# A change to a kernel

A Trainium2 kernel in Tile. Each change is traced through the code before it is run; then its result is given, and at the end why.

## The inputs

From the reference program:

~~~python
kernel_name = 'mk_xattn_ffn_d2_seqx_r4_4afe63'
~~~

The reference program's inputs, by name, type and shape:

~~~text
x: float32 [16, 128, 512]
ctx_1024: float32 [16, 128, 256]
fside_BxSx2_0: float32 [16, 128, 2]
L0_xattn_Wq: float32 [512, 2048]
L0_xattn_Wk: float32 [256, 2048]
L0_xattn_Wv: float32 [256, 2048]
L0_xattn_Wo: float32 [2048, 512]
L0_xattn_gq: float32 [128]
L0_xattn_gk: float32 [128]
L0_ffn_W1: float32 [1024, 512]
L0_ffn_b1: float32 [1024]
L0_ffn_W2: float32 [1024, 1024]
L0_ffn_b2: float32 [1024]
L0_ffn_W3: float32 [512, 1024]
L0_ffn_b3: float32 [512]
L1_xattn_Wq: float32 [512, 512]
L1_xattn_Wkv: float32 [256, 1024]
L1_xattn_Wout: float32 [512, 512]
L1_xattn_bout: float32 [512]
L1_ffn_W_q: float32 [512, 128]
L1_ffn_keys: float32 [2, 64, 64]
L1_ffn_down_embed: float32 [1024, 512]
L1_ffn_up_embed: float32 [1024, 512]
L1_ffn_gate_w: float32 [512, 2048]
L1_ffn_up_w: float32 [512, 2048]
L1_ffn_down_w: float32 [2048, 512]
~~~

## The kernel

This version passes the check below. Parts that the changes do not touch are left out, as marked.

~~~python
# ... lines 1 to 5 stand in the diff
from concourse import mybir
from concourse.masks import make_identity
from concourse._compat import with_exitstack
F32 = mybir.dt.float32
F32R = mybir.dt.float32r
I32 = mybir.dt.int32
U32 = mybir.dt.uint32
AF = mybir.ActivationFunctionType
ALU = mybir.AluOpType
AX = mybir.AxisListType
TC = dict(schedule_with_timeline_sim=True)
P = 128
NT = 16
# ... lines 19 to 24 stand in the diff
    def step(self):
        if not self.done:
            try:
                next(self.gen)
            except StopIteration as e:
                self.value, self.done = e.value, True
    def result(self):
        while not self.done:
            self.step()
        return self.value
def weave(a, b):
    out, k = [], 0
    for i, e in enumerate(a):
        out.append(e)
        while k < len(b) and (k + 1) * len(a) <= (i + 1) * len(b) + len(a) - len(b):
            out.append(b[k])
            k += 1
    return out + b[k:]
@with_exitstack
def block_kernel(ctx: ExitStack, tc: tile.TileContext, A: dict, phases="ABCD"):
    nc = tc.nc
    const = ctx.enter_context(tc.tile_pool(name="const", bufs=1))
    xp = ctx.enter_context(tc.tile_pool(name="xp", bufs=1))
    big = ctx.enter_context(tc.tile_pool(name="big", bufs=8))
    wp = ctx.enter_context(tc.tile_pool(name="wp", bufs=40))
    rawp = ctx.enter_context(tc.tile_pool(name="rawp", bufs=2))
    wkp = ctx.enter_context(tc.tile_pool(name="wkp", bufs=10))
    sm = ctx.enter_context(tc.tile_pool(name="sm", bufs=3))
    psp = ctx.enter_context(tc.tile_pool(name="psp", bufs=8, space=bass.MemoryType.PSUM))
    drp = ctx.enter_context(tc.tile_pool(name="drp", bufs=1, space=bass.MemoryType.DRAM))
    def wk(name, dt=F32):
        return wkp.tile([P, 512], dt, tag="wk", name=name)
    def ps(name):
        return psp.tile([P, 512], F32, tag="ps", name=name)
    def heads(t, n=4):
# ... lines 60 to 112 stand in the diff
            for m in range(8):
                order.append((("B", blk, "w1", m), A["w1"][m]))
                if blk == 0:
                    order += [(("B", "w2", m, u), A["w2"][m, u]) for u in range(2)]
            order += [(("B", blk, "w3", m), A["w3"][m]) for m in range(8)]
    if "C" in phases:
        order += [(("C", "k", c), A["lwkv"][c, 0]) for c in range(2)]
        order += [(("C", "v", c), A["lwkv"][c, 1]) for c in range(2)]
        order += [(("C", "q", c), A["lwq"][c]) for c in range(4)]
        order += [(("C", "o", c), A["lwo"][c]) for c in range(4)]
    if "D" in phases:
        order.append((("D", "pq"), A["pwq"]))
        for m in range(16):
            order += [(("D", nm, m), A[nm][m]) for nm in ("gw", "uw", "dw")]
    index = {k: i for i, (k, _) in enumerate(order)}
    held = {}
    cursor = [0, -1]
# ... lines 130 to 144 stand in the diff
        i = index[key]
        while cursor[0] <= i:
            emit_load()
        cursor[1] = max(cursor[1], i)
        return held[key]
    fence = [index[("C", "o", 3)] if "C" in phases else len(order)]
    def prefetch(ahead):
        if cursor[0] < len(order) and cursor[0] <= min(cursor[1] + ahead, fence[0]):
            emit_load()
    def mm3(out, pairs, start=True, stop=True):
        for i, (lh, ll, rh, rl) in enumerate(pairs):
            nc.tensor.matmul(out, lh, rh, start=start and i == 0, stop=False)
            nc.tensor.matmul(out, lh, rl, start=False, stop=False)
        for i, (lh, ll, rh, rl) in enumerate(pairs):
            nc.tensor.matmul(out, ll, rh, start=False, stop=stop and i == len(pairs) - 1)
    def mm3_steps(out, pairs):
        seq = [(lh, r) for lh, ll, rh, rl in pairs for r in (rh, rl)] + [(ll, rh) for lh, ll, rh, rl in pairs]
        for i, (l, r) in enumerate(seq):
            nc.tensor.matmul(out, l, r, start=i == 0, stop=i == len(seq) - 1)
            yield
    def split(dhi, dlo, src):
        nc.scalar.copy(dhi, src)
        nc.vector.tensor_tensor(dlo, src, dhi, ALU.subtract)
    def rsqrt(shape, v, name):
        r = sm.tile(shape, F32, tag="rs_r", name=f"r_{name}")
        nc.scalar.activation(r, v, AF.Ln)
        nc.scalar.activation(r, r, AF.Exp, scale=-0.5)
        u = sm.tile(shape, F32, tag="rs_u", name=f"u_{name}")
        nc.vector.tensor_tensor(u, r, r, ALU.mult)
        nc.vector.tensor_tensor(u, u, v, ALU.mult)
        nc.vector.tensor_scalar(u, u, -0.5, 1.5, ALU.mult, ALU.add)
        o = sm.tile(shape, F32, tag="rs_o", name=f"o_{name}")
        nc.vector.tensor_tensor(o, r, u, ALU.mult)
        return o
    def layernorm(blk, name, spill=None):
        mv = sm.tile([P, 4, 2], F32, tag="ln_mv", name=f"mv_{name}")
        for t in range(4):
            st = sm.tile([P, 6], F32, tag="ln_st", name=f"st_{name}{t}")
            nc.vector.bn_stats(st, xs[blk * 4 + t])
            nc.vector.bn_aggr(mv[:, t, :], st)
            yield
        v = sm.tile([P, 4], F32, tag="ln_v", name=f"v_{name}")
        nc.vector.tensor_scalar(v, mv[:, :, 1], EPS, None, ALU.add)
        rstd = rsqrt([P, 4], v, f"ln_{name}")
        yield
        hi = big.tile([P, 4, 512], F32R, tag="big", name=f"xh_{name}")
        lo = big.tile([P, 4, 512], F32R, tag="big", name=f"xl_{name}")
        xn = {}
        for t in range(5):
            if t < 4:
                xn[t] = wk(f"xn_{name}{t}")
                nc.vector.tensor_scalar(
                    xn[t], xs[blk * 4 + t], mv[:, t, 0:1], rstd[:, t : t + 1], ALU.subtract, ALU.mult
                )
                if spill is not None:
                    nc.sync.dma_start(out=spill[blk * 4 + t], in_=xn[t])
                yield
            if t > 0:
                src, sl = xn.pop(t - 1), blk_sl(t - 1)
                tp = ps(f"xT_{name}{t}")
                for c in range(4):
                    nc.tensor.transpose(tp[:, blk_sl(c)], src[:, blk_sl(c)], ident)
                split(hi[:, :, sl], lo[:, :, sl], heads(tp))
                yield
        return hi, lo
# ... lines 210 to 219 stand in the diff
    named = {}
    def start_job(key, gen):
        j = Job(gen)
        named[key] = j
        jobs.append(j)
    experts_due = []
    ex_steps = [0]
    def expert_step():
        while experts_due and experts_due[0].done:
            experts_due.pop(0)
        if experts_due:
            experts_due[0].step()
            ex_steps[0] -= 1
    def got(*key):
        return named[key].result()
    def tick():
        while jobs and jobs[0].done:
            jobs.pop(0)
        if jobs:
            jobs[0].step()
    def rows4(pair, sl, n=4):
        hi, lo = pair
        return [(hi[:, c, sl], lo[:, c, sl]) for c in range(n)]
    def ctx2(ct, sl):
        return [(ct[:, c, sl], ct[:, 2 + c, sl]) for c in range(2)]
    if "D" in phases:
        xn_dram = drp.tile([NT, P, D], F32, name="xn_dram")
        ix_dram = drp.tile([8, P, 16], I32, name="ix_dram")
        wt_dram = drp.tile([8, P, 16], F32, name="wt_dram")
# ... lines 249 to 293 stand in the diff
                nc.tensor.transpose(tk[:, blk_sl(hh)], k_sb[:, blk_sl(hh)], ident)
            kT = wk(f"kT{n}")
            nc.scalar.activation(kT, tk, AF.Copy, scale=gs[:, 0:1])
            tq = ps(f"tq{n}")
            for hh in range(4):
                nc.tensor.transpose(tq[:, blk_sl(hh)], q_sb[:, blk_sl(hh)], ident)
            qT = wk(f"qT{n}")
            nc.vector.tensor_copy(qT, tq)
            yield
            s = ps(f"s{n}")
            for hh in range(4):
                nc.tensor.matmul(s[:, blk_sl(hh)], qT[:, blk_sl(hh)], kT[:, blk_sl(hh)], start=True, stop=True)
            mx = sm.tile([P, 4], F32, tag="mx", name=f"mx{n}")
            nc.vector.tensor_reduce(mx, heads(s), AX.X, ALU.max)
            nb = sm.tile([P, 4], F32, tag="nb", name=f"nb{n}")
            nc.vector.scalar_tensor_tensor(nb, mx, -1.0, rq, ALU.mult, ALU.mult)
# ... lines 310 to 320 left out
            tp = ps(f"tp{n}")
            for hh in range(4):
                nc.tensor.transpose(tp[:, blk_sl(hh)], pr[:, blk_sl(hh)], ident)
            pT = wk(f"pT{n}")
            nc.vector.tensor_copy(pT, tp)
            yield
            o = ps(f"o{n}")
            for hh in range(4):
                nc.tensor.matmul(o[:, blk_sl(hh)], v_sb[:, blk_sl(hh)], pT[:, blk_sl(hh)], start=True, stop=True)
            oh = wk(f"oh{n}", F32R)
            ol = wk(f"ol{n}", F32R)
            split(oh, ol, o)
            yield
            y = ps(f"y{n}")
            mm3(y, [(oh[:, blk_sl(hh)], ol[:, blk_sl(hh)]) + wt for hh, wt in enumerate(w("wo", 4))])
            nc.vector.tensor_tensor(xs[i], y, xs[i], ALU.add)
# ... lines 337 to 377 stand in the diff
            r = wk(f"r{n}")
            nc.scalar.activation(r, src, AF.Relu, bias=bias)
            nc.vector.tensor_copy(dhi, r)
            nc.vector.tensor_tensor(dlo, r, dhi, ALU.subtract)
        st = {}
        def h1_seg(blk, m):
            if m == 0:
                st["h1h", blk] = [big.tile([P, 4, 512], F32R, tag="big", name=f"h1h{blk}{u}") for u in range(2)]
                st["h1l", blk] = [big.tile([P, 4, 512], F32R, tag="big", name=f"h1l{blk}{u}") for u in range(2)]
            xh, xl = got("xB", blk)
            wh, wl = W("B", blk, "w1", m)
            p1 = ps(f"p1{blk}{m}")
            mm3(p1, [(wh[:, blk_sl(c)], wl[:, blk_sl(c)], xh[:, c, :], xl[:, c, :]) for c in range(4)])
            u, v = divmod(m, 4)
            relu_split(st["h1h", blk][u][:, v, :], st["h1l", blk][u][:, v, :], p1, b1[:, m : m + 1], f"1_{blk}{m}")
            if m == 4:
                for t in range(4):
                    xt = xs[blk * 4 + t]
# ... lines 396 to 401 stand in the diff
            for c in range(8):
                wh, wl = W("B", "w2", m, c // 4)
                cs = blk_sl(c % 4)
                pairs.append((wh[:, cs], wl[:, cs], st["h1h", blk][c // 4][:, c % 4, :], st["h1l", blk][c // 4][:, c % 4, :]))
            mm3(p2, pairs)
            h2h = wk(f"h2h{blk}{m}", F32R)
            h2l = wk(f"h2l{blk}{m}", F32R)
            relu_split(h2h, h2l, p2, b2[:, m : m + 1], f"2_{blk}{m}")
            st["h2", blk, m] = (h2h, h2l)
        def w3_seg(blk, m):
            if m == 0:
                st["acc", blk] = [ps(f"acc{blk}{t}") for t in range(4)]
            w3 = W("B", blk, "w3", m)
            h2h, h2l = st.pop(("h2", blk, m))
            for t in range(4):
                mm3(st["acc", blk][t], [(h2h[:, blk_sl(t)], h2l[:, blk_sl(t)]) + w3], start=m == 0, stop=m == 7)
            if m == 7:
                for t in range(4):
                    xt = xs[blk * 4 + t]
                    nc.vector.tensor_tensor(xt, st["acc", blk][t], xt, ALU.add)
        segs, tail = [begin], []
        for blk in range(4):
            segs += weave([lambda blk=blk, m=m: h1_seg(blk, m) for m in range(8)], tail)
            segs.append(lambda blk=blk: h2_seg(blk, 0))
            for m in range(1, 8):
# ... lines 427 to 450 stand in the diff
            t2 = wk(f"t2{n}")
            for t, tab in ((t1, cos_t), (t2, sin_t)):
                eng.tensor_tensor(
                    v4(t), v4(src), tab[:, i, :].unsqueeze(1).unsqueeze(3).to_broadcast([P, 32, 8, 2]), ALU.mult
                )
            o = wk(f"ro{n}")
            eng.tensor_tensor(v4(o)[:, :, :, 0], v4(t1)[:, :, :, 0], v4(t2)[:, :, :, 1], ALU.subtract)
            eng.tensor_tensor(v4(o)[:, :, :, 1], v4(t1)[:, :, :, 1], v4(t2)[:, :, :, 0], ALU.add)
            return o
        st = {}
        def k_seg(i):
            blk, t = divmod(i, 4)
            pk = ps(f"ck_{i}")
            mm3(pk, [a + W("C", "k", c) for c, a in enumerate(ctx2(got("ctC", blk), blk_sl(t)))])
            ks = wk(f"cks_{i}")
            nc.scalar.copy(ks, pk)
            st["ks", i] = ks
        def q_seg(i):
            blk, t = divmod(i, 4)
            pq = ps(f"cq_{i}")
            st["pq", i] = pq
            yield from mm3_steps(pq, [a + W("C", "q", c) for c, a in enumerate(rows4(got("xC", blk), blk_sl(t)))])
# ... lines 473 to 476 left out
        def v_seg(i):
            blk, t = divmod(i, 4)
            pv = ps(f"cv_{i}")
# ... lines 480 to 483 left out
        def t_seg(i):
            kr, qr = st.pop(("kr", i)), st.pop(("qr", i))
            tk = ps(f"ctk_{i}")
            for c in range(4):
                nc.tensor.transpose(tk[:, blk_sl(c)], kr[:, blk_sl(c)], ident)
            kk = big.tile([P, 2, 4, 2, P], F32R, tag="big", name=f"kk_{i}")
            for e, mk in ((0, ke), (1, ko)):
                nc.scalar.activation(kk[:, 0, :, e, :], heads(tk), AF.Copy, scale=mk)
                nc.vector.scalar_tensor_tensor(
                    kk[:, 1, :, e, :], heads(tk), mk, kk[:, 0, :, e, :], ALU.mult, ALU.subtract
                )
            tq = ps(f"ctq_{i}")
            for c in range(4):
                nc.tensor.transpose(tq[:, blk_sl(c)], qr[:, blk_sl(c)], ident)
            qh = wp.tile([P, 512], F32R, tag="w", name=f"qh_{i}")
            ql = wp.tile([P, 512], F32R, tag="w", name=f"ql_{i}")
            split(qh, ql, tq)
# ... lines 501 to 510 stand in the diff
                for z, (a, b) in enumerate(((qh, kh), (qh, kl), (ql, kh))):
                    for r in range(4):
                        rr = slice(32 * r, 32 * r + 32)
                        nc.tensor.matmul(
                            sb[r][:, c2 * 256 : c2 * 256 + 256],
                            a[rr, blk_sl(2 * u + c2)],
                            b[rr, 2 * u + c2].rearrange("p e k -> p (e k)"),
                            start=z == 0,
                            stop=z == 2,
                            tile_position=(32 * r, 0),
                        )
                    if 3 * c2 + z >= 2 * u:
                        next(fill, None)
            for _ in fill:
                pass
            st["s", i, u] = sb
# ... lines 527 to 544 left out
        def pt_seg(i, u):
            pT = []
            for r in range(4):
                pr, _ = st.pop(("p", i, u, r))
# ... lines 549 to 558 left out
        def av_seg(i, u):
# ... lines 560 to 563 left out
            for c2 in range(2):
                c = 2 * u + c2
                for e in range(2):
                    for r in range(4):
                        o0 = c * P + 32 * r
                        nc.tensor.matmul(
                            o[32 * r : 32 * r + 32, blk_sl(c)],
                            vmask[i % 2][e][:, o0 : o0 + 32],
                            pT[r][:, c2 * 256 + e * P : c2 * 256 + e * P + P],
# ... lines 573 to 579 left out
                split(oh, ol, o)
                st["oo", i] = oh, ol
        def out_seg(i):
            oh, ol = st.pop(("oo", i))
            y = ps(f"cy_{i}")
            yield from mm3_steps(y, [(oh[:, blk_sl(c)], ol[:, blk_sl(c)]) + W("C", "o", c) for c in range(4)])
# ... lines 586 to 594 stand in the diff
        do(rope_seg, 0)
        do(v_seg, 0)
        do(k_seg, 1)
# ... lines 598 to 604 stand in the diff
            do(norm, i, 0, 0)
            do(exp_seg, i, 0, 2)
            do(pt_seg, i - 1, 1)
            do(norm, i, 0, 1)
# ... lines 609 to 621 stand in the diff
            do(norm, i, 1, 0)
            do(norm, i, 1, 1)
# ... lines 624 to 634 stand in the diff
            if ("xD", b) not in named:
# ... lines 636 to 647 stand in the diff
            wh, wl = W("D", "pq")
            pq = ps(f"dq{b}")
            mm3(pq, [(wh[:, blk_sl(c)], wl[:, blk_sl(c)], xh[:, c, :], xl[:, c, :]) for c in range(4)])
            qT = wk(f"dqT{b}")
            nc.scalar.copy(qT, pq)
            st["qT", b] = qT
        def route_seg(b):
# ... lines 655 to 657 left out
            rt = ps(f"drt{b}")
            qT = st.pop(("qT", b))
            for t in range(4):
                nc.tensor.matmul(rt[:, blk_sl(t)], qT[:, blk_sl(t)], st["keys"][:, b // 2, :], start=True, stop=True)
# ... lines 662 to 670 left out
        def route(q):
# ... lines 672 to 675 left out
            it = wk(f"dit{q}", I32).rearrange("p (z j k) -> p z j k", z=8, j=8)
# ... lines 677 to 679 left out
            pk = un[:, 0]
# ... lines 681 to 740 left out
        def experts(i):
# ... lines 742 to 756 left out
            yield
            for n in range(16):
                if n + AHEAD < 16:
                    gather(n + AHEAD)
                r = rows.pop(n)
                if n < 8:
                    nc.vector.tensor_tensor_reduce(
                        r, r, xn, 1.0, 0.0, ALU.mult, ALU.add, ew[:, n : n + 1]
                    )
                    if n == 7:
                        nc.scalar.activation(cc, ew, AF.Silu)
                        nc.vector.tensor_tensor(cc, cc, wtn[:, i % 8, :], ALU.mult)
                else:
                    nc.vector.scalar_tensor_tensor(
# ... lines 771 to 788 stand in the diff
            nc.vector.tensor_tensor(ml, mid, mh, ALU.subtract)
            st["mid", g, b, m] = (mh, ml)
        def dn_seg(g, b, m):
            if m == 0:
                st["acc", g, b] = [ps(f"dacc{g}{b}{t}") for t in range(4)]
            dw = W("D", "dw", GS * g + m)
            mh, ml = st.pop(("mid", g, b, m))
            if m == GS - 1 and g == NG - 1:
                while experts_due:
                    expert_step()
            for t in range(4):
                mm3(st["acc", g, b][t], [(mh[:, blk_sl(t)], ml[:, blk_sl(t)]) + dw], start=m == 0, stop=m == GS - 1)
                if m == GS - 1:
                    i = b * 4 + t
                    nc.vector.tensor_tensor(xs[i], st["acc", g, b][t], xs[i], ALU.add)
                    if g == NG - 1:
                        nc.sync.dma_start(out=A["out"][i], in_=xs[i])
        segs = [begin]
        prev = None
        for g in range(NG):
            for b in range(4):
# ... lines 810 to 818 stand in the diff
        return segs, [lambda k=prev: dn_seg(*k)]
    ahead = {"A": 8, "B": 8, "C": 8, "D": 3}
    segs, tail = [], []
# ... lines 822 to 829 stand in the diff
    owed = 0.0
    for k, (s_, ph) in enumerate(segs):
        s_()
        tick()
        if experts_due:
            owed += ex_steps[0] / max(len(segs) - k - 12, 1)
            while owed >= 1:
                expert_step()
                owed -= 1
        prefetch(ahead[ph])
    if "D" not in phases:
        for i in range(NT):
            nc.sync.dma_start(out=A["out"][i], in_=xs[i])
def layout(inputs):
    f = {k: np.asarray(v) for k, v in inputs.items()}
# ... lines 845 to 872 left out
    cst = np.zeros((P, 16), np.float32)
# ... lines 874 to 891 left out
~~~

## The check

Each version is built for the chip and then run in the instruction-level simulator with its race detector on. The run must end, and the outputs must be finite and agree with the reference within bounds. A version can fail by a data race, a semaphore race, a deadlock, NaN or inf, wrong values, a read of memory that it has not written, or a refusal by the build. The simulator fills memory that was never written with NaN and refuses most reads of bytes that still belong to an earlier tile. Tile gives a tile its slot at its first write; tiles of one tag take their slots in the order in which the code first writes them, while other ready work may be reordered; a deadlock over slots is found when the kernel is built.

## Change 1, to the kernel above

~~~diff
--- before.py
+++ after.py
@@ -1,5 +1,5 @@
 import math
-from contextlib import ExitStack
+from contextlib import ExitStack, contextmanager
 import numpy as np
 import concourse.bass as bass
 import concourse.tile as tile
@@ -19,6 +19,8 @@
 NTOK = 2048
 D = 512
 EPS = 1e-5
+B_TAIL = 5
+WEAVE = {"A": 1, "B": 7, "C": 6, "D": 5}
 class Job:
     def __init__(self, gen):
         self.gen, self.value, self.done = gen, None, False
@@ -60,53 +62,83 @@
         return t.rearrange("p (h d) -> p h d", h=n)
     def blk_sl(h):
         return slice(h * P, (h + 1) * P)
-    cst = const.tile([P, 16], F32, name="cst")
-    nc.sync.dma_start(out=cst, in_=A["cst"])
-    ke, ko = cst[:, 0:1], cst[:, 1:2]
+    nc.scalar.preload_act_table_set("natural_log_exp_and_others")
     ident = const.tile([P, P], F32, name="ident")
     make_identity(nc, ident)
+    cst = const.tile([P, 16], F32, name="cst")
+    ke, ko = cst[:, 0:1], cst[:, 1:2]
     cos_t = const.tile([P, NT, 8], F32, name="cos_t")
     sin_t = const.tile([P, NT, 8], F32, name="sin_t")
-    if "C" in phases:
+    def rotary_tables():
+        load(cst, A["cst"])
         fs = sm.tile([P, NT, 2], F32, tag="fs", bufs=1, name="fs")
-        nc.sync.dma_start(out=fs, in_=A["fside"])
-        ang = wk("ang")[:, : NT * 8]
-        av = ang.rearrange("p (i a f) -> p i a f", a=2, f=4)
+        load(fs, A["fside"])
+        ve = nc.gpsimd
+        rot = wk("rot")
+        r, n, z, p = (rot[:, blk_sl(j)] for j in range(4))
+        rv = r.rearrange("p (i a f) -> p i a f", a=2, f=4)
         for f in range(4):
-            nc.vector.tensor_scalar(av[:, :, :, f], fs, float(np.float32(10000.0) ** np.float32(-f / 4)), None, ALU.mult)
-        MAGIC = 12582912.0
-        C1, C2 = 6.28125, float(np.float32(2 * math.pi - 6.28125))
-        C3 = 2 * math.pi - 6.28125 - C2
-        HALF_PI = math.pi / 2
-        LIM = float(np.nextafter(np.float32(math.pi), np.float32(0)))
-        for dst, quarter, off in ((sin_t, 0.0, 0.0), (cos_t, 0.25, HALF_PI)):
-            n = wk("turns")[:, : NT * 8]
-            nc.vector.tensor_scalar(n, ang, 1.0 / (2 * math.pi), quarter, ALU.mult, ALU.add)
-            nc.vector.tensor_scalar(n, n, MAGIC, None, ALU.add)
-            nc.vector.tensor_scalar(n, n, -MAGIC, None, ALU.add)
-            r = wk("angr")[:, : NT * 8]
-            nc.vector.scalar_tensor_tensor(r, n, -C1, ang, ALU.mult, ALU.add)
-            nc.vector.scalar_tensor_tensor(r, n, -C2, r, ALU.mult, ALU.add)
-            nc.vector.scalar_tensor_tensor(r, n, -C3, r, ALU.mult, ALU.add)
-            nc.vector.tensor_scalar(r, r, off, LIM, ALU.add, ALU.min)
-            nc.vector.tensor_scalar(r, r, -LIM, None, ALU.max)
-            sin_inst = nc.scalar.activation(dst.rearrange("p i a -> p (i a)"), r, AF.Sin)
-        with tc.issue_after(sin_inst.ins):
-            nc.scalar.preload_act_table_set("natural_log_exp_and_others")
-    else:
-        nc.scalar.preload_act_table_set("natural_log_exp_and_others")
+            ve.tensor_scalar(rv[:, :, :, f], fs, 0.5 * float(np.float32(10000.0) ** np.float32(-f / 4)), None, ALU.mult)
+        yield
+        magic = 12582912.0
+        ve.tensor_scalar(n, r, 1.0 / math.pi, magic, ALU.mult, ALU.add)
+        ve.tensor_scalar(n, n, -magic, None, ALU.add)
+        c1 = 3.140625
+        c2 = float(np.float32(math.pi - c1))
+        for c in (c1, c2, math.pi - c1 - c2):
+            ve.scalar_tensor_tensor(r, n, -c, r, ALU.mult, ALU.add)
+        ve.tensor_tensor(z, r, r, ALU.mult)
+        yield
+        s_, c_ = (t.rearrange("p i a -> p (i a)") for t in (sin_t, cos_t))
+        for dst, first in ((s_, 3), (c_, 2)):
+            ks = range(first + 12, first - 2, -2)
+            for j, k in enumerate(ks):
+                coef = (-1.0) ** (k // 2) / math.factorial(k)
+                if j == 0:
+                    ve.tensor_scalar(dst, z, coef, None, ALU.mult)
+                else:
+                    ve.scalar_tensor_tensor(dst, dst, coef, z, ALU.add, ALU.mult)
+            yield
+        ve.scalar_tensor_tensor(s_, s_, 1.0, r, ALU.add, ALU.mult)
+        ve.tensor_scalar(c_, c_, 1.0, None, ALU.add)
+        ve.scalar_tensor_tensor(p, s_, -2.0, s_, ALU.mult, ALU.mult)
+        ve.scalar_tensor_tensor(s_, s_, 2.0, c_, ALU.mult, ALU.mult)
+        ve.tensor_scalar(c_, p, 1.0, None, ALU.add)
+    first_loads = []
+    def load(dst, src, first=False):
+        if first:
+            first_loads.append(tc.keep_in_program_order(nc.sync.dma_start(out=dst, in_=src)))
+        elif first_loads:
+            with tc.issue_after(first_loads[-1].ins):
+                nc.sync.dma_start(out=dst, in_=src)
+        else:
+            nc.sync.dma_start(out=dst, in_=src)
+    @contextmanager
+    def in_order():
+        done, last = {id(i) for i in nc.cur_bb.bb.instructions}, {}
+        yield
+        for i in nc.cur_bb.bb.instructions:
+            if id(i) in done:
+                continue
+            if i.engine in last:
+                tc.add_manual_dep(
+                    i, last[i.engine],
+                    mybir.DependencyInfo(mybir.DependencyClass.NoSync, mybir.DependencyReason.DATA),
+                    reason="in_order",
+                )
+            last[i.engine] = i.name
     xs = [xp.tile([P, D], F32, name=f"x{i}") for i in range(NT)]
     x_loaded = [0]
     def load_x(upto):
         while x_loaded[0] < upto:
             i = x_loaded[0]
-            nc.sync.dma_start(out=xs[i], in_=A["x"][i])
+            load(xs[i], A["x"][i], i < 4 or i >= 8)
             x_loaded[0] += 1
     order = []
     if "A" in phases:
         for h in range(2):
             for g in range(4):
-                for nm, cnt in (("wk", 2), ("wq", 4), ("wv", 2), ("wo", 4)):
+                for nm, cnt in (("wk", 2), ("wv", 2), ("wq", 4), ("wo", 4)):
                     order += [(("A", h, g, nm, c), A[nm][g, c]) for c in range(cnt)]
     if "B" in phases:
         for blk in range(4):
@@ -130,15 +162,16 @@
     def emit_load():
         key, src = order[cursor[0]]
         name = "_".join(map(str, key))
-        raw = rawp.tile([P, 512], F32, tag="raw", name=f"raw_{name}")
-        nc.sync.dma_start(out=raw, in_=src)
+        early = cursor[0] < 12
+        raw = (wp if early else rawp).tile([P, 512], F32, tag="w" if early else "raw", name=f"raw_{name}")
+        load(raw, src, early)
         hi = wp.tile([P, 512], F32R, tag="w", name=f"h_{name}")
         lo = wp.tile([P, 512], F32R, tag="w", name=f"l_{name}")
         if cursor[0] % 2:
             nc.scalar.copy(hi, raw)
         else:
             nc.vector.tensor_copy(hi, raw)
-        nc.gpsimd.tensor_tensor(lo, raw, hi, ALU.subtract)
+        (nc.vector if early and cursor[0] % 2 else nc.gpsimd).tensor_tensor(lo, raw, hi, ALU.subtract)
         held[key] = (hi, lo)
         cursor[0] += 1
     def W(*key):
@@ -210,10 +243,11 @@
     def load_ctx(blk, name):
         ct = big.tile([P, 4, 512], F32R, tag="big", name=f"ct_{name}")
         for c in range(2):
-            raw = rawp.tile([P, 512], F32, tag="raw", name=f"rc_{name}{c}")
-            nc.sync.dma_start(out=raw, in_=A["ctxT"][c, :, blk * 512 : (blk + 1) * 512])
+            early = name == "a0"
+            raw = (wk if early else lambda q: rawp.tile([P, 512], F32, tag="raw", name=q))(f"rc_{name}{c}")
+            load(raw, A["ctxT"][c, :, blk * 512 : (blk + 1) * 512], early)
             nc.vector.tensor_copy(ct[:, c, :], raw)
-            nc.gpsimd.tensor_tensor(ct[:, 2 + c, :], raw, ct[:, c, :], ALU.subtract)
+            (nc.vector if early and c else nc.gpsimd).tensor_tensor(ct[:, 2 + c, :], raw, ct[:, c, :], ALU.subtract)
             yield
         return ct
     jobs = []
@@ -249,45 +283,72 @@
     def phase_a():
         gs = const.tile([P, 1], F32, name="gs")
         gkt = const.tile([P, 1], F32, name="gkt")
-        nc.sync.dma_start(out=gs, in_=A["gq"])
-        nc.sync.dma_start(out=gkt, in_=A["gk"])
-        nc.vector.tensor_tensor(gs, gs, gkt, ALU.mult)
-        nc.vector.tensor_scalar(gs, gs, 1.0 / math.sqrt(128.0), None, ALU.mult)
-        def inv_rms(src, n, junk):
-            ss = sm.tile([P, 4], F32, tag="ss", name=f"ss{n}")
+        def squares(src, ss, junk):
             for hh in range(4):
                 nc.scalar.activation(
                     junk[:, blk_sl(hh)], src[:, blk_sl(hh)], AF.Square, accum_out=ss[:, hh : hh + 1]
                 )
-            ms = sm.tile([P, 4], F32, tag="ms", name=f"ms{n}")
+        def inv_rms(ss, w, n):
+            ms = sm.tile([P, w], F32, tag=f"ms{w}", bufs=3 if w == 4 else 1, name=f"ms{n}")
             nc.vector.tensor_scalar(ms, ss, 1.0 / 128.0, EPS, ALU.mult, ALU.add)
-            return rsqrt([P, 4], ms, f"a{n}")
+            return rsqrt([P, w], ms, f"a{n}")
+        EARLY = 4
+        EARLY = 4
+        made = {}
+        def early_tile(nm, g, i):
+            if g or i >= EARLY:
+                return wk(f"{nm}{g}_{i}")
+            if nm not in made:
+                made[nm] = big.tile([P, 4, 512], F32, tag="big", name=f"early_{nm}")
+            return made[nm][:, i, :]
+        def ctx_product(nm, h, g, i):
+            blk, t = divmod(i, 4)
+            out = ps(f"p{nm[1]}{g}_{i}")
+            mm3(out, [a + W("A", h, g, nm, c) for c, a in enumerate(ctx2(got("ctA", blk), blk_sl(t)))])
+            return out
+        def keys(ks):
+            w = 4 * len(ks)
+            ss = sm.tile([P, w], F32, tag=f"ss{w}", bufs=3 if w == 4 else 1, name=f"ssk{ks[0][1]}_{ks[0][2]}")
+            raw = []
+            for z, (h, g, i) in enumerate(ks):
+                pk, k_sb = ctx_product("wk", h, g, i), early_tile("k", g, i)
+                squares(pk, ss[:, 4 * z : 4 * z + 4], k_sb)
+                raw.append((pk, k_sb))
+                yield
+            rk = inv_rms(ss, w, f"k{ks[0][1]}_{ks[0][2]}")
+            for z, (k, (pk, k_sb)) in enumerate(zip(ks, raw)):
+                nc.vector.tensor_tensor(
+                    heads(k_sb), heads(pk), rk[:, 4 * z : 4 * z + 4].unsqueeze(2).to_broadcast([P, 4, P]), ALU.mult
+                )
+                made[("k",) + k] = k_sb
+        def values(h, g, i):
+            key = ("v", h, g, i)
+            if key not in made:
+                pv = ctx_product("wv", h, g, i)
+                made[key] = early_tile("v", g, i)
+                nc.scalar.copy(made[key], pv)
+            return made[key]
         def iteration(h, g, i):
             blk, t = divmod(i, 4)
             sl = blk_sl(t)
             n = f"{g}_{i}"
             def w(nm, cnt):
                 return [W("A", h, g, nm, c) for c in range(cnt)]
-            cp = ctx2(got("ctA", blk), sl)
-            pk = ps(f"pk{n}")
-            mm3(pk, [a + b for a, b in zip(cp, w("wk", 2))])
-            k_sb = wk(f"k{n}")
-            rk = inv_rms(pk, "k" + n, k_sb)
-            nc.vector.tensor_tensor(
-                heads(k_sb), heads(pk), rk.unsqueeze(2).to_broadcast([P, 4, P]), ALU.mult
-            )
+            if ("k", h, g, i) not in made:
+                for _ in keys([(h, g, i)]):
+                    pass
+            k_sb = made["k", h, g, i]
             yield
             pq = ps(f"pq{n}")
             mm3(pq, [a + b for a, b in zip(rows4(got("xA", blk), sl), w("wq", 4))])
             q_sb = wk(f"q{n}")
             junk = wk(f"j{n}")
             nc.scalar.copy(q_sb, pq)
-            rq = inv_rms(pq, "q" + n, junk)
-            yield
-            pv = ps(f"pv{n}")
-            mm3(pv, [a + b for a, b in zip(cp, w("wv", 2))])
-            v_sb = wk(f"v{n}")
-            nc.scalar.copy(v_sb, pv)
+            ssq = sm.tile([P, 4], F32, tag="ss4", name=f"ssq{n}")
+            squares(pq, ssq, junk)
+            rq = inv_rms(ssq, 4, "q" + n)
+            yield
+            v_sb = values(h, g, i)
             yield
             tk = ps(f"tk{n}")
             for hh in range(4):
@@ -337,41 +398,79 @@
             yield
         todo = [(h, g, i) for h in range(2) for g in range(4) for i in range(h * 8, h * 8 + 8)]
         its = [iteration(*k) for k in todo]
-        adv = [lambda it=it: next(it) for it in its]
-        segs = [adv[0]] * 4
+        at = [0] * len(todo)
+        K, Q, V, T, S, PT, AV, WO = range(1, 9)
+        def to(n, stage):
+            if 0 <= n < len(todo):
+                while at[n] < stage:
+                    next(its[n])
+                    at[n] += 1
+        segs = []
+        last = len(todo) - 1
         for n, (h, g, i) in enumerate(todo):
-            cur, last = [adv[n]], adv[n - 1 : n] if n else []
-            nxt = adv[n + 1 : n + 2]
-            segs += nxt + cur + last + nxt + cur + nxt + nxt + cur
+            for m, stage in (
+                (n + 1, K), (n, S), (n - 1, WO), (n + 1, Q), (n, PT), (n + 1, V), (n + 1, T), (n, AV),
+            ):
+                if m < last or m == last and stage <= S:
+                    segs.append(lambda m=m, stage=stage: to(m, stage))
+            if (h, g) == (0, 2):
+                segs.append(lambda i=i: load_x(9 + i))
             if (h, g) == (0, 3) and i == 4:
                 segs.append(lambda: start_half(2, 3))
             if (h, g) == (1, 0) and i == 10:
                 segs.append(lambda: start_job(("xB", 0), layernorm(0, "b0")))
-        tail = [adv[-1]]
+        tail = [lambda stage=stage: to(last, stage) for stage in (PT, AV, WO)]
         def start_half(*blks):
             for b in blks:
+                load_x(4 * b + 4)
                 start_job(("ctA", b), load_ctx(b, f"a{b}"))
                 start_job(("xA", b), layernorm(b, f"a{b}"))
         def begin():
-            start_half(0)
-            got("ctA", 0)
-            W("A", 0, 0, "wk", 1)
-            load_x(4)
-            W("A", 0, 0, "wq", 3)
-            got("xA", 0)
-            load_x(8)
+            start_job(("ctA", 0), load_ctx(0, "a0"))
+            start_job(("xA", 0), layernorm(0, "a0"))
+            ln = named["xA", 0].step
+            kjob = Job(keys(todo[:EARLY]))
+            k = kjob.step
+            v = [lambda n=n: values(*todo[n]) for n in range(EARLY)]
+            wq = [lambda c=c: W("A", 0, 0, "wq", c) for c in range(4)]
+            with in_order():
+                got("ctA", 0)
+                W("A", 0, 0, "wk", 1)
+                W("A", 0, 0, "wv", 1)
+                load_x(4)
+                load(gs, A["gq"], True)
+                load(gkt, A["gk"], True)
+                for f in (
+                    k, v[0], ln, ln, ln, ln, ln, k, v[1], k, ln, ln, ln, wq[0], k, wq[1], ln, ln, wq[2], ln, ln,
+                    wq[3], ln, v[2], kjob.result,
+                ):
+                    f()
+                got("xA", 0)
+                nc.vector.tensor_tensor(gs, gs, gkt, ALU.mult)
+                nc.vector.tensor_scalar(gs, gs, 1.0 / math.sqrt(128.0), None, ALU.mult)
+                to(0, Q)
+                values(*todo[3])
+                to(0, T)
+            to(1, Q)
+            to(0, S)
+            to(1, T)
+            to(2, Q)
+            W("A", 0, 0, "wo", 3)
             start_half(1)
-            load_x(16)
+            start_job(("rot",), rotary_tables())
         return [begin] + segs, tail
+    def prep_c(b):
+        start_job(("ctC", b), load_ctx(b, f"c{b}"))
+        start_job(("xC", b), layernorm(b, f"c{b}"))
     def phase_b():
         b1 = const.tile([P, 8], F32, name="b1")
         b2 = const.tile([P, 8], F32, name="b2")
         brow = const.tile([P, 512], F32, tag="row", name="brow")
         def begin():
             load_x(16)
-            nc.sync.dma_start(out=b1, in_=A["b1"])
-            nc.sync.dma_start(out=b2, in_=A["b2"])
-            nc.sync.dma_start(out=brow, in_=A["b3"].to_broadcast([P, 512]))
+            load(b1, A["b1"])
+            load(b2, A["b2"])
+            load(brow, A["b3"].to_broadcast([P, 512]))
             if ("xB", 0) not in named:
                 start_job(("xB", 0), layernorm(0, "b0"))
         def relu_split(dhi, dlo, src, bias, n):
@@ -396,6 +495,8 @@
                     nc.gpsimd.tensor_tensor(xt, xt, brow, ALU.add)
             if m == 7 and blk < 3:
                 start_job(("xB", blk + 1), layernorm(blk + 1, f"b{blk + 1}"))
+            if m == 7 and blk == 3 and "C" in phases:
+                prep_c(0)
         def h2_seg(blk, m):
             p2 = ps(f"p2{blk}{m}")
             pairs = []
@@ -427,24 +528,23 @@
                 segs.append(lambda blk=blk, m=m: h2_seg(blk, m))
                 segs.append(lambda blk=blk, m=m: w3_seg(blk, m - 1))
             tail = [lambda blk=blk: w3_seg(blk, 7)]
-        return segs, tail
+        n = B_TAIL - 1
+        return segs[:-n], segs[-n:] + tail
     def phase_c():
         orow = const.tile([P, 512], F32, tag="row", name="orow")
         vmask = []
         def begin():
             load_x(16)
+            if ("rot",) not in named:
+                start_job(("rot",), rotary_tables())
+            got("rot")
             nc.sync.dma_start(out=orow, in_=A["lbo"].to_broadcast([P, 512]))
             for pp in range(2):
                 vmask.append([wp.tile([P, 512], F32, tag="w", name=f"vm{pp}{e}") for e in range(2)])
                 for t in vmask[pp]:
                     nc.gpsimd.memset(t, 0.0)
-            for b in range(4):
-                if ("xC", b) not in named:
-                    prep(b)
-                    break
-        def prep(b):
-            start_job(("ctC", b), load_ctx(b, f"c{b}"))
-            start_job(("xC", b), layernorm(b, f"c{b}"))
+            if ("xC", 0) not in named:
+                prep_c(0)
         def rope(eng, src, i, n):
             v4 = lambda t: t.rearrange("p (h a e) -> p h a e", h=32, e=2)
             t1 = wk(f"t1{n}")
@@ -501,10 +601,6 @@
             st["qk", i] = qh, ql, kk[:, 0], kk[:, 1]
         def s_seg(i, u, fill_fn, fill_i):
             fill = fill_fn(fill_i) if 0 <= fill_i < NT else iter(())
-            if i == NT:
-                for _ in fill:
-                    pass
-                return
             qh, ql, kh, kl = st["qk", i]
             sb = [ps(f"cs_{i}_{u}{r}") for r in range(4)]
             for c2 in range(2):
@@ -586,9 +682,18 @@
             nc.gpsimd.tensor_tensor(xs[i], xs[i], orow, ALU.add)
             nc.vector.tensor_tensor(xs[i], y, xs[i], ALU.add)
         segs = [begin]
+        tail = []
         def do(fn, i, *args):
-            if 0 <= i < NT:
-                segs.append(lambda: fn(i, *args))
+            if not 0 <= i < NT:
+                return
+            step = lambda: fn(i, *args)
+            if cut[0] and fn in (pt_seg, av_seg, s_seg):
+                tail.append([step])
+            elif tail:
+                tail[-1].append(step)
+            else:
+                segs.append(step)
+        cut = [False]
         do(k_seg, 0)
         do(krope_seg, 0)
         segs.append(lambda: list(q_seg(0)))
@@ -598,7 +703,10 @@
         do(krope_seg, 1)
         do(t_seg, 0)
         for i in range(NT + 1):
-            segs.append(lambda i=i: s_seg(i, 0, q_seg, i + 1))
+            if i == NT - 1:
+                segs.append(lambda: fence.__setitem__(0, len(order)))
+                cut[0] = True
+            do(s_seg, i, 0, q_seg, i + 1)
             do(norm, i - 1, 1, 2)
             do(norm, i - 1, 1, 3)
             do(exp_seg, i, 0, 0, 1)
@@ -609,13 +717,13 @@
             do(rope_seg, i + 1)
             do(exp_seg, i, 0, 3)
             if i % 4 == 0 and i < 12:
-                segs.append(lambda b=i // 4 + 1: prep(b))
+                segs.append(lambda b=i // 4 + 1: prep_c(b))
             do(k_seg, i + 2)
             do(av_seg, i - 1, 1)
             do(norm, i, 0, 2)
             do(norm, i, 0, 3)
             do(t_seg, i + 1)
-            segs.append(lambda i=i: s_seg(i, 1, out_seg, i - 1))
+            do(s_seg, i, 1, out_seg, i - 1)
             do(exp_seg, i, 1, 0, 1)
             do(krope_seg, i + 2)
             do(pt_seg, i, 0)
@@ -624,11 +732,12 @@
             do(exp_seg, i, 1, 2, 3)
             do(v_seg, i + 1)
             do(av_seg, i, 0)
-            if i == NT - 1:
-                segs.append(lambda: fence.__setitem__(0, len(order)))
             if "D" in phases and i in (12, 15):
-                segs.append(lambda b=(i - 12) // 3: start_job(("xD", b), layernorm(b, f"d{b}", xn_dram)))
-        return segs, []
+                (tail[-1] if tail else segs).append(
+                    lambda b=(i - 12) // 3: start_job(("xD", b), layernorm(b, f"d{b}", xn_dram))
+                )
+        tail.append([lambda: list(out_seg(NT - 1))])
+        return segs, [lambda g=g: [f() for f in g] for g in tail]
     def phase_d():
         st = {}
         def start_ln(b):
@@ -636,12 +745,14 @@
                 start_job(("xD", b), layernorm(b, f"d{b}", xn_dram))
         def begin():
             load_x(16)
+            if ("rot",) not in named:
+                nc.sync.dma_start(out=cst, in_=A["cst"])
             keyt = st["keys"] = wp.tile([P, 2, P], F32, tag="w", name="keyt")
             nc.vector.memset(keyt, 0.0)
             for t in range(2):
                 for s in range(2):
                     nc.sync.dma_start(out=keyt[64 * s : 64 * s + 64, t, 64 * s : 64 * s + 64], in_=A["keys"][t])
-            for b in range(4):
+            for b in range(3):
                 start_ln(b)
         def qt_seg(b):
             xh, xl = got("xD", b)
@@ -771,18 +882,18 @@
                         xs[i], r, cc[:, n - 8 : n - 7], xs[i], ALU.mult, ALU.add
                     )
                 yield
-        def gu_seg(g, b, m):
+        def gate_seg(g, b, m, nm):
             xh, xl = got("xD", b)
             mm_ = GS * g + m
-            outs = []
-            for nm in ("gw", "uw"):
-                wh, wl = W("D", nm, mm_)
-                p = ps(f"d{nm}{b}_{mm_}")
-                mm3(p, [(wh[:, blk_sl(c)], wl[:, blk_sl(c)], xh[:, c, :], xl[:, c, :]) for c in range(4)])
-                outs.append(p)
-            mid = wk(f"dmid{b}_{mm_}")
-            nc.scalar.activation(mid, outs[0], AF.Silu)
-            nc.vector.tensor_tensor(mid, mid, outs[1], ALU.mult)
+            wh, wl = W("D", nm, mm_)
+            p = ps(f"d{nm}{b}_{mm_}")
+            mm3(p, [(wh[:, blk_sl(c)], wl[:, blk_sl(c)], xh[:, c, :], xl[:, c, :]) for c in range(4)])
+            if nm == "gw":
+                mid = st["gate"] = wk(f"dmid{b}_{mm_}")
+                nc.scalar.activation(mid, p, AF.Silu)
+                return
+            mid = st.pop("gate")
+            nc.vector.tensor_tensor(mid, mid, p, ALU.mult)
             mh = wk(f"dmh{b}_{mm_}", F32R)
             ml = wk(f"dml{b}_{mm_}", F32R)
             nc.scalar.copy(mh, mid)
@@ -810,9 +921,12 @@
                 if g == 0:
                     segs.append(lambda b=b: qt_seg(b))
                 for m in range(GS):
-                    segs.append(lambda k=(g, b, m): gu_seg(*k))
+                    segs.append(lambda k=(g, b, m): gate_seg(*k, "gw"))
+                    segs.append(lambda k=(g, b, m): gate_seg(*k, "uw"))
                     if g == 0 and m == 0:
                         segs.append(lambda b=b: route_seg(b))
+                    if (g, b, m) == (0, 0, 1):
+                        segs.append(lambda: start_ln(3))
                     if prev:
                         segs.append(lambda k=prev: dn_seg(*k))
                     prev = (g, b, m)
@@ -822,8 +936,9 @@
     for ph, fn in (("A", phase_a), ("B", phase_b), ("C", phase_c), ("D", phase_d)):
         if ph in phases:
             s2, t2 = fn()
-            n = 3 * len(tail) + 1 if tail else 0
-            s2 = weave(s2[:n], tail) + s2[n:]
+            n = WEAVE[ph]
+            a, b = s2[1:n], tail
+            s2 = s2[:1] + (weave(a, b) if len(a) >= len(b) else weave(b, a)) + s2[n:]
             segs += [(s_, ph) for s_ in s2]
             tail = t2
     segs += [(s_, phases[-1]) for s_ in tail]
~~~

### Trace

1. Hunks in order.
   - Imports, plus `B_TAIL` and the `WEAVE` table.
   - The sin/cos tables move from `AF.Sin` to a GpSimd polynomial generator. It touches `cst`, `fs`, one `wk` tile and `cos_t`/`sin_t`.
   - `load` and `in_order` are added; x loads gain ordering; weight order becomes wk, wv, wq, wo.
   - `emit_load` takes its first 12 raw tiles from tag "w". `load_ctx` for "a0" takes raw tiles from "wk".
   - Phase A gains batched `keys` (tags ss16/ms16, bufs 1), `values`, two early "big" tiles and the stage driver `to`.
   - B keeps its last 5 segments as tail, and `prep_c(0)` moves into B.
   - C gains a tail from i=15 and an explicit final `out_seg`. The fence opens earlier.
   - D starts three layernorms in `begin`, the fourth later, and splits `gu_seg` in two.
   - The final weave changes.

2. Rotary maths. With r = angle/2, n = round(r/π), and r becomes r − nπ, so |r| ≤ π/2. For the sine, `first`=3 gives k = 15,13,…,3; the sign (-1)^(k//2) gives −1/3! at k=3. For the cosine, k = 14,…,2 with −1/2! at k=2. The loop forms (dst+coef)·z, and then `(s_+1)*r` and `c_+1`. The last lines give p = −2s², s = 2sc, c = 1−2s², which are sin 2r and cos 2r. An odd n flips both s and c, and neither product changes. At r = π/2 the first dropped sine term is near 6e-12. `p` is formed before `s_` is overwritten, and `s_` uses `c_` before it is replaced. All operands are SBUF, which GpSimd may access.

3. Who writes `cst` before `ke`, `ko` are read? `load(cst, A["cst"])` runs in the "rot" job. Phase A's `begin` starts it, and C's `got("rot")` finishes it before any `t_seg`. `load` is bound before the generator's first step. D reloads `cst` only when "rot" was never named.

4. Batched keys in `begin`. There are four `k` steps (pk0..pk3), and `kjob.result` then runs `inv_rms`. Four PSUM slots of 8 are held. Meanwhile pv0, pv1, the transpose tiles and pv2 each leave through a copy or `split` emitted at once, so at most about 5 are live at any program point. Could `in_order` deadlock? Each engine follows program order, and every slot needed is freed by earlier instructions, since slots come from a free pool. The scale tile is [P,16], and `rk[:, 4*z:4*z+4]` matches the columns that `squares` wrote. `k_sb` serves first as junk output and is then overwritten by the multiply; Tile tracks that order.

5. Layernorm steps. The generator has 4+1+1+6+1 = 13 yields. The list holds 5+3+2+2+1 = 13 `ln` calls, and `got("xA", 0)` finishes it. `gs` and `gkt` are loaded before the multiply, which precedes `to(0, T)`, where `gs` is the activation scale.

6. Tag "big", 8 slots: early_k, early_v, ct_a0, xh, xl, then ct_a1 and its xh, xl make exactly 8. The early tiles serve only g=0, i<4, so they are free before `start_half(2, 3)`.

7. Tag "w", 40 slots: 12 early weights use 36 tiles, of which 12 are raw and freed at once. Group steady state is 24 plus 8 prefetched weights (16), giving 40. At a group change only wo of the old group is still to be read.

8. Stages. Old `adv` made 4 calls as next, 3 as current and 1 as last, hence 8 yields, matching K..WO = 1..8; the S yield lies in left-out lines. `begin` takes iteration 0 to S, 1 to T and 2 to Q. For n=0 the driver then does PT and AV; for n=1 it does S, WO of 0, and so on. The last iteration stops at S, and the tail gives PT, AV, WO.

9. A into B: `weave(6, 3)` puts WO after h1(4). By then about 15 B weights are emitted (30 tiles, some w1 already dead) beside 8 wo tiles, which is within 40.

10. B into C. The tail is h2(3,6), w3 5, h2 7, w3 6, w3 7, interleaved with k, krope, q, rope, v of 0. PSUM holds 4 acc, a waiting pq and one working tile. Big holds h1's four tiles plus three for `prep_c(0)`, 7 of 8. `orow` reuses brow's slot; brow's printed reader is in `h1_seg`, already emitted. `layernorm(0, "c0")` reads xs[0..3], finished by w3(0,7).

11. C tail. From i=15 every `do` goes to `tail` in order; `s_seg(16)` is skipped. pt(15,1) and av(15,1) precede the added `out_seg(15)`, so every `st` key is written before its pop.

12. Is xD1 started twice? D's `begin` runs before the tail and calls `start_ln(1)`. The tail's lambda for i=15 then calls `start_job(("xD",1), …)` without the `not in named` guard, so yes. The second job reads xs[4..7] before anything in D changes them: `qt_seg(1)` forces it through `got`, and block 1's `dn_seg` comes later. The first job is ahead in `jobs`, and about two dozen ticks cover its 14 steps. Both spill identical rows to `xn_dram`, and the first pair of big tiles has no reader, so they free at once. Repeated tile names occurred before too: `wk("turns")` was called twice. The duplicate costs time only.

13. xD3 starts at m=1, after `s2[:5]`, and so after the tail's `out_seg(15)`. xD2 needs xs[8..11], done before D.

14. Tag "wk" in the C/D weave: qT and `st["gate"]` are held across C groups. At pt(15,0)/exp(15,1) the count may reach 10, if the probability tiles and their transposes are both "wk"; those lines are left out. Layernorm's xn could then wait, but av(15,0) frees four tiles and its printed `split` serves only the finished output. No cycle is shown.

15. `gate_seg` gw always precedes uw with no other gate between, so the single "gate" key is safe. One bank per call lowers PSUM pressure.

16. SBUF growth is roughly half a KiB in `sm`; the total cannot be formed from the printed lines.

17. Weighing: the doubled xD1 job is harmless, and no printed line gives a cycle, an unwritten read or wrong algebra. The riskiest access is the second xD1's read of xs[4..7] and its respill, closed by `got("xD", b)` in `qt_seg` ahead of block 1's update. What remains is slot pressure in "wk" and unseen builder helpers. The forecast is a pass.

Verdict before the run: it passes the check (chance of passing: 72 in 100).

### Result

The version was refused by the build.

~~~text
ValueError: I-731: Engine Pool is invalid for TensorScalarPtr instruction. Must be DVE. A scalar_tensor_tensor runs only on the Vector engine (DVE), and the compiler refuses the program. Use nc.vector.scalar_tensor_tensor
  line 948, in block_kernel: tick()
  line 273, in tick: jobs[0].step()
  line 30, in step: next(self.gen)
  line 89, in rotary_tables: ve.scalar_tensor_tensor(r, n, -c, r, ALU.mult, ALU.add)
~~~

## Trying a fix

The message says that Pool cannot run the TensorScalarPtr instruction of a `scalar_tensor_tensor`, which is for DVE only. In `rotary_tables`, `ve = nc.gpsimd` sends all the table arithmetic to Pool. The `tensor_scalar` calls before it are accepted, and line 89, `ve.scalar_tensor_tensor(r, n, -c, r, ...)`, is refused on a `tick` of the "rot" job. Step 2 of the trace checked only the algebra and the memory. The same call stands four times more: in the polynomial loop, for `(s_+1)*r`, for `p` and for `2sc`. A repair that keeps this work on Pool has to give each a form that Pool accepts. Since the change moved this work to GpSimd, each becomes a `tensor_scalar` and a `tensor_tensor` there, rather than all moving to DVE. The scratch is `p`, unused until the end, and -2s² goes to `r`, dead by then.

~~~diff
--- before.py
+++ after.py
@@ -77,4 +77,7 @@
         rot = wk("rot")
         r, n, z, p = (rot[:, blk_sl(j)] for j in range(4))
+        def fused(out, a, scalar, b, op0, op1):
+            ve.tensor_scalar(p, a, scalar, None, op0)
+            ve.tensor_tensor(out, p, b, op1)
         rv = r.rearrange("p (i a f) -> p i a f", a=2, f=4)
         for f in range(4):
@@ -87,5 +90,5 @@
         c2 = float(np.float32(math.pi - c1))
         for c in (c1, c2, math.pi - c1 - c2):
-            ve.scalar_tensor_tensor(r, n, -c, r, ALU.mult, ALU.add)
+            fused(r, n, -c, r, ALU.mult, ALU.add)
         ve.tensor_tensor(z, r, r, ALU.mult)
         yield
@@ -98,11 +101,11 @@
                     ve.tensor_scalar(dst, z, coef, None, ALU.mult)
                 else:
-                    ve.scalar_tensor_tensor(dst, dst, coef, z, ALU.add, ALU.mult)
-            yield
-        ve.scalar_tensor_tensor(s_, s_, 1.0, r, ALU.add, ALU.mult)
+                    fused(dst, dst, coef, z, ALU.add, ALU.mult)
+            yield
+        fused(s_, s_, 1.0, r, ALU.add, ALU.mult)
         ve.tensor_scalar(c_, c_, 1.0, None, ALU.add)
-        ve.scalar_tensor_tensor(p, s_, -2.0, s_, ALU.mult, ALU.mult)
-        ve.scalar_tensor_tensor(s_, s_, 2.0, c_, ALU.mult, ALU.mult)
-        ve.tensor_scalar(c_, p, 1.0, None, ALU.add)
+        fused(r, s_, -2.0, s_, ALU.mult, ALU.mult)
+        fused(s_, s_, 2.0, c_, ALU.mult, ALU.mult)
+        ve.tensor_scalar(c_, r, 1.0, None, ALU.add)
     first_loads = []
     def load(dst, src, first=False):
~~~

Pool now gets only `tensor_scalar`, already accepted at line 89's predecessors, and `tensor_tensor`, which the kernel uses there elsewhere. The scratch `p` is written before each read, `r` carries -2s² past the second product, and no tile or byte is added. The rounding stays fp32. What weighs against a pass is what the refusal hid: "wk" slots with `rot` held over several ticks, the tails of C and D, and the doubled xD1 job. Chance of passing: 69 in 100.

The patched version passed the check.

The pass confirms that the refusal is cured: the 18 fused calls became 36 that Pool accepts, and the table work stays on GpSimd as the change wanted. It gives up only the fused form, at the price of more Pool instructions. The slot worries of the forecast did not come about in the check; the patched version was not run on a chip. The unguarded second start of xD1, harmless in that run, remains to be tidied.

## Why change 1 failed

The deciding rule comes from the message: the build accepts a `scalar_tensor_tensor` on the Vector engine alone. Before the change the table code issued its three reduction steps as `nc.vector.scalar_tensor_tensor`, which is legal; the polynomial and double-angle calls are new with the change. No order of instructions or data could have cured the move to the alias `ve`.

On a chip. The build refuses this version, so no program exists and nothing reaches a chip.

The trace in hindsight. Step 2 went wrong. It checked the algebra of the polynomial and then closed engine legality with "All operands are SBUF, which GpSimd may access." That settles only where the operands lie. It assumed without checking that Pool accepts the instruction itself.

The removed lines showed the risk: the same form of three-step reduction stood there on `nc.vector`. The other printed uses, for `nb`, for `kk` and in `experts`, also stand on `nc.vector`. The printed compute calls written with `nc.gpsimd` outside the generator are only `tensor_tensor` and `memset`. That pattern does not prove a ban, but it marks the opcode as one to check against Pool.

Step 17 repeats the gap: it ranks the second xD1 job as the riskiest access and leaves the engine move out. The counts recomputed in steps 2, 5 and 9 hold. The failing build stopped before it could test the slot arguments of steps 6 to 14. The patched version passed with those lines unchanged, so no deadlock over slots arose there, though the pass does not prove each count.

To carry over. When a change moves code to another engine, above all through an alias such as `ve`, check each distinct instruction for that engine as well as the memory of its operands. `scalar_tensor_tensor` on `nc.gpsimd` is refused by the build, although the `tensor_scalar` calls before it were accepted.
